# A change to a kernel

A Trainium2 kernel in raw Bass. Each change is traced through the code before it is run; then its result is given, and at the end why.

## The inputs

From the reference program:

~~~python
kernel_name = 'mk_gnn_ffn_d1_gnn_r32_94fe14'
~~~

The reference program's inputs, by name, type and shape:

~~~text
x: float32 [625, 512]
src: int32 [20000]
dst: int32 [20000]
L0_gnn_W: float32 [512, 512]
L0_gnn_b_w: float32 [512]
L0_gnn_a: float32 [1024]
L0_gnn_b_a: float32 []
L0_ffn_Wr: float32 [512, 8]
L0_ffn_br: float32 [8]
L0_ffn_W1: float32 [8, 512, 512]
L0_ffn_b1: float32 [8, 512]
L0_ffn_W2: float32 [8, 512, 512]
L0_ffn_b2: float32 [8, 512]
~~~

## The kernel

This version passes the check below. Parts that the changes do not touch are left out, as marked.

~~~python
from contextlib import ExitStack
import concourse.bass as bass
from concourse import mybir
F32 = mybir.dt.float32
BF16 = mybir.dt.bfloat16
I32 = mybir.dt.int32
U32 = mybir.dt.uint32
ALU = mybir.AluOpType
ACT = mybir.ActivationFunctionType
AX_X = mybir.AxisListType.X
N = 625
D = 512
E = 20000
NE = 8
NB = 5
BP = N // NB
KB = D // 128
EPS = 1e-5
SLOPE = 0.2
MAX_W = 3e38
MIN_DEN = 1e-38
CH = 128
NCH = -(-E // CH)
TAIL = E - (NCH - 1) * CH
HC = (NCH - 1) // 2
# ... lines 26 to 28 left out
GN = 100
GC = GN // STEP
NG = -(-N // GN)
NP = NG * GN
GW = GN * NB
# ... lines 34 to 39 stand in the diff
CAP = 128
ROUNDS = -(-N // CAP)
ROW = D + 5
GATE, TOK, MEAN, VAR, RSTD = D, D + 1, D + 2, D + 3, D + 4
HH = D // 2 + 1
FAR = 65536.0
BASE = 4096.0
NO_TOKEN = 1 << 20
WBUF = 4
def gnn_ffn(nc, x, src, dst, w_gnn, b_w, a, b_a, w_r, b_r, w1, b1, w2, b2, out):
    ctx = ExitStack()
    with ctx:
        def sb(name, shape, dt=F32):
            return ctx.enter_context(nc.sbuf_tensor(name, shape, dt))
        def sem(name):
            return ctx.enter_context(nc.semaphore(name))
        rows = sb("rows", [BP, NB, ROW])
        xn = sb("xn", [BP, NB, D])
        xnT = sb("xnT", [128, KB, N])
        hx = sb("hx", [BP, NB, D + 3])
        wexp_xsT = sb("wexp_xsT", [128, NB * NP])
# ... lines 61 to 74 stand in the diff
        b1_row = sb("b1_row", [NE * KB, 128])
        b1T = sb("b1T", [128, NE * KB])
        w1_sb = sb("w1_sb", [128, WBUF, KB, D])
        w2_sb = sb("w2_sb", [128, WBUF, KB, D])
# ... lines 79 to 88 left out
        key_f = sb("key_f", [128, 2, 2, CH])
# ... lines 90 to 92 left out
        key_d = sb("key_d", [128, 2, NCH, 2], BF16)
# ... lines 94 to 100 left out
        ones_f = sb("ones_f", [128, 128])
        ones_b = sb("ones_b", [128, 128], BF16)
        zeros_b = sb("zeros_b", [128, 512], BF16)
        ident = sb("ident", [128, 128])
        lower = sb("lower", [BP, BP], BF16)
        bad = sb("bad", [128, 1])
        flags = sb("flags", [1, 2], I32)
        stats = sb("stats", [BP, 2, 6])
        mv = sb("mv", [BP, NB, 2])
# ... lines 110 to 118 stand in the diff
        raw = sb("raw", [BP, NB, NE])
        lg = sb("lg", [BP, NB, NE])
# ... lines 121 to 131 left out
        slot_i = sb("slot_i", [BP, NB], I32)
        novr = sb("novr", [BP, 1])
        xs_dram = nc.dram_tensor("xs_dram", [NE * CAP, ROW], F32, kind="Internal").ap()
# ... lines 135 to 145 stand in the diff
        gen_bank = pb[4]
        agg_bank = [(pb[6], pb[7]), (pb[5], pb[0])]
        turn2_bank = [pb[1], pb[2]]
        logit_bank, rank_bank = pb[3], pb[4]
        over_sum = pb[3][0:1, 64:65]
        xsT_bank = [pb[1], pb[2]]
        l1_bank = [(pb[3], pb[4]), (pb[5], pb[6])]
        l2_bank = [pb[7], pb[0]]
# ... lines 154 to 162 stand in the diff
        fill_made = sem("fill_made")
        fill_stored = sem("fill_stored")
        pool_chain = sem("pool_chain")
        ones_made = sem("ones_made")
        consts_made = sem("consts_made")
        dve_chain = sem("dve_chain")
        keys_made = sem("keys_made")
# ... lines 170 to 176 stand in the diff
        rstd_ready = sem("rstd_ready")
        xn_turned = sem("xn_turned")
        xnT_ready = sem("xnT_ready")
# ... lines 180 to 198 stand in the diff
        onehots_made = sem("onehots_made")
        onehots_free = sem("onehots_free")
        counts_done = sem("counts_done")
        wt_done = sem("wt_done")
        gen_made = sem("gen_made")
# ... lines 204 to 214 stand in the diff
        over_flag = sem("over_flag")
        slots_ready = sem("slots_ready")
# ... lines 217 to 230 left out
        y_ready = sem("y_ready")
        out_written = sem("out_written")
# ... lines 233 to 244 stand in the diff
                    sp.wait_ge(l2_done, n - WBUF + 1)
                sp.dma_start(w1_sb[:, e % WBUF, :, :],
                             w1[e].rearrange("(k p) f -> p k f", p=128)).then_inc(w_loaded[e], 16)
                sp.dma_start(w2_sb[:, e % WBUF, :, :],
                             w2[e].rearrange("(k p) f -> p k f", p=128)).then_inc(w_loaded[e], 16)
            def load_slots(r):
                sp.wait_ge(rows_scattered, (r + 1) * (16 * NB))
                for e in range(NE):
                    sp.dma_start(xs[:, e, :], xs_dram[e * CAP:(e + 1) * CAP, :]).then_inc(xs_loaded[e], 16)
            for e in range(WBUF):
                load_weights(0, e)
            sp.wait_ge(wt_done, NG)
            sp.dma_start(b2_bc, b2.partition_broadcast(128)).then_inc(b2_loaded, 16)
# ... lines 258 to 260 left out
            sp.wait_ge(over_flag, 1)
# ... lines 262 to 271 left out
        def _(pool):
            chain = [0]
            def link(ins):
                chain[0] += 1
                ins.then_inc(pool_chain, 1)
                pool.wait_ge(pool_chain, chain[0])
            nc.gpsimd.memset(edge_i[:, 0, :, :], -1).then_inc(edges_padded, 1)
            nc.gpsimd.memset(edge_i[:, 1, :, :], N - 1).then_inc(edges_padded, 1)
            nc.gpsimd.memset(ones_f[:, :], 1.0).then_inc(ones_made, 1)
            link(nc.gpsimd.memset(ident[:, :], 0.0))
            nc.gpsimd.affine_select(out=ident[:, :], in_=ident[:, :], compare_op=ALU.not_equal, fill=1.0,
                                    base=0, pattern=[[-1, 128]], channel_multiplier=1).then_inc(consts_made, 1)
            nc.gpsimd.iota(iota_b[:, :], pattern=[[1, CH]], base=0, channel_multiplier=0,
# ... lines 285 to 309 stand in the diff
            nc.gpsimd.iota(iota_g[:, :], pattern=[[1, GW]], base=0, channel_multiplier=0,
                           allow_small_or_imprecise_dtypes=True)
# ... lines 312 to 321 stand in the diff
                pool.wait_ge(slots_ready, r * NB + b + 1)
                pool.sem_inc(pool_gate, 1)
                pool.indirect_dma_start(
                    out=xs_dram, out_offset=bass.IndirectOffsetOnAxis(ap=slot_i[:, b:b + 1].bitcast(U32), axis=0),
                    in_=rows[:, b, :], in_offset=None, bounds_check=slot_bound,
                    oob_is_err=False).then_inc(rows_scattered, 16)
            def scatter_out(r):
                for e in range(NE):
                    pool.wait_ge(y_ready, r * NE + e + 1)
                    pool.sem_inc(pool_gate, 1)
                    pool.indirect_dma_start(
                        out=out, out_offset=bass.IndirectOffsetOnAxis(ap=xs[:, e, TOK:TOK + 1].bitcast(U32), axis=0),
# ... lines 334 to 343 stand in the diff
            pool.wait_ge(over_flag, 1)
            more = pool.value_load(flags[0:1, 1:2])
            with pool.If(more != 0):
# ... lines 347 to 349 left out
                    scatter_out(r)
                    pool.wait_ge(out_written, r * (16 * NE) + 16 * NE)
# ... lines 352 to 400 stand in the diff
                               turn2_bank[b % 2][:, 0:KB * BP].rearrange("p (k n) -> p k n", k=KB)).then_inc(xn2T_ready, 1)
            def gate(b):
                act.wait_ge(shift_ready, b + 1)
                nc.scalar.activation(gate_e[:, b, :], shifted[:, b, :], ACT.Exp,
                                     accum_out=gsum[:, b:b + 1]).then_inc(gates_exp, 1)
# ... lines 406 to 437 left out
        def _(dve):
            chain = [0]
            def link(ins):
                chain[0] += 1
                ins.then_inc(dve_chain, 1)
                dve.wait_ge(dve_chain, chain[0])
            def make_keys():
                live = slice(0, HC + 1)
                dve.wait_ge(edges_loaded, 4 * 16)
                link(nc.vector.tensor_copy(edge_f[live, :, :, :], edge_i[live, :, :, :]))
                srcf, dstf, hi = edge_f[live, 0, :, :], edge_f[live, 1, :, :], hi_f[live, :, :]
                link(nc.vector.tensor_scalar(hi, srcf, float(BP), None, ALU.is_ge))
                for k in range(2, NB):
                    link(nc.vector.scalar_tensor_tensor(hi, srcf, float(BP * k), hi, ALU.is_ge, ALU.add))
# ... lines 452 to 487 stand in the diff
                    dve.wait_ge(onehots_free, q - RB + 1)
                to = ring[:, (q % RB) * BAT:(q % RB) * BAT + n, :]
                for s, c0, w in ((0, 0, CH), (1, CH, WC)):
                    shape = [128, n, w // 2, 2]
                    ins = nc.vector.tensor_tensor(
                        to[:, :, c0:c0 + w].rearrange("p c (w t) -> p c w t", t=2),
                        iota_b[:, 0:w].rearrange("p (w t) -> p w t", t=2).unsqueeze(1).to_broadcast(shape),
                        key_d[:, s, q * BAT:q * BAT + n, :].unsqueeze(2).to_broadcast(shape), ALU.is_equal)
                ins.then_inc(onehots_made, 1)
            def weigh(g, ready, ps, done):
                at = bass.ds(g * GN, GN)
                dve.wait_ge(*ready)
                nc.vector.scalar_tensor_tensor(wt[:, :, at], wexp[:, :, at], MAX_W,
                                               ps[0:BP, 0:GW].rearrange("p (n k) -> p k n", k=NB),
# ... lines 502 to 557 stand in the diff
                    with dve.Fori(0, NCH) as c:
                        dve.wait_ge(gen_used, g * NCH + c + 1)
                        nc.vector.tensor_scalar(gen_a[:, :], iota_b[:, :], keyT[:, 0, bass.ds(c, 1)], None, ALU.is_equal)
                        nc.vector.tensor_scalar(gen_b[:, :], iota_g[:, :], keyT[:, 1, bass.ds(c, 1)], None,
                                                ALU.is_equal).then_inc(gen_made, 1)
# ... lines 563 to 568 stand in the diff
                link(nc.vector.tensor_scalar(den[:, b % 2, 0:1], pc[0:BP, HH:HH + 1], MIN_DEN, None, ALU.max))
                link(nc.vector.reciprocal(den[:, b % 2, 1:2], den[:, b % 2, 0:1]))
                nc.vector.scalar_tensor_tensor(rows[:, b, 0:HH], pa[0:BP, 0:HH], den[:, b % 2, 1:2], rows[:, b, 0:HH],
                                               ALU.mult, ALU.add)
                nc.vector.scalar_tensor_tensor(rows[:, b, HH:D], pc[0:BP, 0:D - HH], den[:, b % 2, 1:2],
                                               rows[:, b, HH:D], ALU.mult, ALU.add).then_inc(x2_ready, 1)
                dve.wait_ge(x2_ready, b + 1)
                link(nc.vector.bn_stats(stats[:, b % 2, :], rows[:, b, 0:D]))
                nc.vector.bn_aggr(rows[:, b, MEAN:MEAN + 2], stats[:, b % 2, :]).then_inc(var_ready, 1)
            def choose(b):
                dve.wait_ge(logits_done, b + 1)
                dve.wait_ge(var_ready, NB + b + 1)
                link(nc.vector.scalar_tensor_tensor(raw[:, b, :], minus_wr[:, :], rows[:, b, MEAN:MEAN + 1],
                                                    logit_bank[0:BP, b * NE:(b + 1) * NE], ALU.mult, ALU.add))
                dve.wait_ge(rstd_ready, NB + b + 1)
# ... lines 584 to 591 left out
                nc.vector.tensor_scalar(shifted[:, b, :], lg[:, b, :], mx[:, b:b + 1], None,
                                        ALU.subtract).then_inc(shift_ready, 1)
            def find_slot(b):
# ... lines 595 to 598 left out
                link(nc.vector.tensor_tensor_reduce(out=prod[:, b, :], in0=rank_bank[0:BP, b * NE:(b + 1) * NE],
                                                    in1=hot[:, b, :], scale=1.0, scalar=BASE, op0=ALU.mult, op1=ALU.add,
                                                    accum_out=rank[:, b:b + 1]))
                link(nc.vector.tensor_scalar(over[:, b:b + 1], rank[:, b:b + 1], BASE + CAP, FAR, ALU.is_ge, ALU.mult))
# ... lines 603 to 609 stand in the diff
                if b >= 1:
                    find_slot(b - 1)
                choose(b)
            find_slot(NB - 1)
            nc.vector.tensor_reduce(novr[:, :], over[:, :], AX_X, ALU.add).then_inc(over_made, 1)
            dve.wait_ge(over_summed, 1)
            nc.vector.tensor_copy(flags[0:1, 1:2], over_sum).then_inc(over_flag, 1)
            def round_dve(r, step):
# ... lines 618 to 620 left out
                def normalise(e):
# ... lines 622 to 624 left out
                    nc.vector.tensor_scalar(xs_n[:, e % 2, :], xs[:, e, 0:D], xs[:, e, MEAN:MEAN + 1],
                                            xs[:, e, RSTD:RSTD + 1], ALU.subtract, ALU.mult).then_inc(xs_n_ready, 1)
# ... lines 627 to 657 left out
            with dve.If(more != 0):
                with dve.Fori(1, ROUNDS) as r:
                    dve.wait_ge(rows_scattered, r * (16 * NB))
                    nc.vector.tensor_scalar(rank[:, :], rank[:, :], -float(CAP), None, ALU.add).then_inc(round_chain, 1)
                    dve.wait_ge(round_chain, r * 4 - 3)
                    nc.vector.tensor_scalar(over[:, :], rank[:, :], BASE + CAP, FAR, ALU.is_ge, ALU.mult).then_inc(round_chain, 1)
                    nc.vector.scalar_tensor_tensor(under[:, :], rank[:, :], BASE, emin[:, :], ALU.is_lt,
                                                   ALU.mult).then_inc(round_chain, 1)
                    dve.wait_ge(round_chain, r * 4 - 1)
                    nc.vector.scalar_tensor_tensor(over[:, :], under[:, :], -FAR, over[:, :], ALU.mult,
                                                   ALU.add).then_inc(round_chain, 1)
                    dve.wait_ge(round_chain, r * 4)
                    nc.vector.tensor_tensor(over[:, :], over[:, :], emin[:, :], ALU.add).then_inc(slot_chain, 1)
                    dve.wait_ge(slot_chain, r)
                    nc.vector.tensor_tensor(slot_i[:, :], over[:, :], rank[:, :], ALU.add).then_inc(slots_ready, NB)
# ... lines 673 to 683 stand in the diff
                if b >= 2:
                    pe.wait_ge(xnT_ready, b - 1)
                for k in range(KB):
# ... lines 687 to 729 stand in the diff
            def count(c):
                s, q = c % RING, c // BAT
                if c % BAT == 0:
# ... lines 733 to 736 left out
                for g in range(g0, g1 + 1):
# ... lines 738 to 740 left out
                    ins = nc.tensor.matmul(count_bank[g][:, c0 - g * GW:c1 - g * GW], ring[:, s, 0:CH],
                                           ring[:, s, CH + c0 - lo:CH + c1 - lo], start=g not in opened, stop=False,
                                           skip_group_check=True)
                    opened.add(g)
                    if g == g0 and (c == NCH - 1 or (lo + STEP * NB) // GW > g0 >= 0 and lo >= 0):
                        ins.then_inc(counts_done, 1)
                        if g1 == g0 and c % BAT == BAT - 1:
# ... lines 748 to 763 stand in the diff
                pe.wait_ge(wt_done, NG)
                with pe.Fori(0, NG) as g:
                    pe.wait_ge(gen_wt, g * 2 + 1)
                    nc.tensor.matmul(gen_bank[:, :], zeros_b[:, 0:128], zeros_b[:, :], start=True, stop=False,
                                     skip_group_check=True)
                    with pe.Fori(0, NCH) as c:
                        pe.wait_ge(gen_made, g * NCH + c + 1)
                        nc.tensor.matmul(gen_bank[:, 0:GW], gen_a[:, :], gen_b[:, :], start=False, stop=False,
                                         skip_group_check=True).then_inc(gen_used, 1)
# ... lines 773 to 789 stand in the diff
                    pe.wait_ge(wt_done, NG)
                if b >= 2:
                    pe.wait_ge(xn2T_ready, b - 1)
                for k in range(KB):
                    last = nc.tensor.transpose(turn2_bank[b % 2][:, k * BP:(k + 1) * BP], rows[:, b, k * 128:(k + 1) * 128],
                                               ident[0:BP, 0:BP])
                last.then_inc(xn2_turned, 1)
            def route(b):
# ... lines 798 to 800 left out
                for k in range(KB):
                    last = nc.tensor.matmul(logit_bank[0:BP, b * NE:(b + 1) * NE], xnT[:, k, b * BP:(b + 1) * BP],
                                            wr_sb[:, k, :], start=(k == 0), stop=(k == KB - 1))
                last.then_inc(logits_done, 1)
            def order(b):
# ... lines 806 to 808 left out
                to = rank_bank[0:BP, b * NE:(b + 1) * NE]
# ... lines 810 to 818 stand in the diff
                        route(b - 1)
# ... lines 820 to 827 left out
            nc.tensor.matmul(over_sum, novr[:, :], ones_f[0:BP, 0:1], start=True, stop=True).then_inc(over_summed, 1)
# ... lines 829 to 897 left out
~~~

## The check

Each version is built for the chip and then run in the instruction-level simulator with its race detector on. The run must end, and the outputs must be finite and agree with the reference within bounds. A version can fail by a data race, a semaphore race, a deadlock, NaN or inf, wrong values, a read of memory that it has not written, or a refusal by the build. The simulator fills memory that was never written with NaN and refuses most reads of bytes that still belong to an earlier tile. The race detector takes semaphore waits and drains, with what follows from them, as order. Queue order serves between TensorE's matmuls and transposes, except in the row-tile case below; on another engine it does not order a compute instruction's write after an earlier compute instruction's read, whatever the distance. It also counts as data races, when nothing orders them, two engines on one PSUM bank and 32-partition quadrant, reads included; two matmuls from different row tiles of one tiling mode into one bank and quadrant; and two Pool instructions in which different Q7 cores both read or both write the same 16 partitions, the cores being counted from each operand's start partition. A wait on an engine's compute instruction covers its earlier compute instructions. Most reads of SBUF or PSUM bytes last written under another tensor's name are refused, padding included.

## Change 1, to the kernel above

~~~diff
--- before.py
+++ after.py
@@ -34,6 +34,10 @@
 WC = WIN * NB
 BAT = 5
 NBAT = -(-NCH // BAT)
+LATE_H = (24, 46)
+EARLY_AGG = (114,) * NB
+SMALL_AFTER = 12
+WEIGH = {q: g for g, q in enumerate((22, 23, 25, 27, 29))}
 RB = 16
 RING = RB * BAT
 OHW = CH + WC
@@ -61,14 +65,13 @@
         wexp = wexp_xsT[0:BP, :].rearrange("p (k n) -> p k n", k=NB)
         wt_fill = sb("wt_fill", [128, NB * NP])
         fill = wt_fill[:, 0:ROW]
-        a_row = wt_fill[0:1, ROW:ROW + 3 * D].rearrange("p (t n) -> p t n", t=3)
         wt = wt_fill[0:BP, :].rearrange("p (k n) -> p k n", k=NB)
-        e2_diag = sb("e2_diag", [BP, 2 * N])
-        e2 = e2_diag[:, :].rearrange("p (s n) -> p s n", s=2)
-        diag = e2_diag[:, 0:N].rearrange("p (k n) -> p k n", k=NB)
+        diag = sb("diag", [BP, NB, BP])
+        sd_low = sb("sd_low", [BP, N])
         wg = sb("wg", [128, KB, D + 2])
         a_bc = sb("a_bc", [128, 2, D])
-        bw_bc = sb("bw_bc", [128, D + 2])
+        bw_bc = sb("bw_bc", [128, D])
+        c_src = sb("c_src", [128, 2])
         ba_bc = sb("ba_bc", [128, 1])
         wr_sb = sb("wr_sb", [128, KB, NE])
         br_bc = sb("br_bc", [BP, NE])
@@ -110,9 +113,12 @@
         rstd1 = sb("rstd1", [BP, NB])
         vare = sb("vare", [BP, NB])
         minus_half = sb("minus_half", [BP, 1])
-        junk = wexp_xsT[:, 0:D]
-        junk_p = wt_fill[:, ROW + 3 * D:ROW + 5 * D].rearrange("p (t n) -> p t n", t=2)
+        junk = wexp_xsT[:, 0:(KB - 1) * 2 * D].rearrange("p (t n) -> p t n", n=D)
+        junk_p = wt_fill[:, ROW:ROW + 3 * D].rearrange("p (t n) -> p t n", t=3)
+        shift1 = sb("shift1", [BP, NB])
+        warm = sb("warm", [BP, 1])
         s_low = sb("s_low", [BP, NB])
+        s_rest = sb("s_rest", [BP, NB])
         minus_wr = sb("minus_wr", [BP, NE])
         den = sb("den", [BP, 2, 2])
         first_slot = sb("first_slot", [BP, NE])
@@ -135,11 +141,10 @@
         pb = [ctx.enter_context(nc.psum_tensor(f"pb{i}", [128, 512], F32)) for i in range(8)]
         turn_bank = [pb[6], pb[7]]
         key_bank = pb[5]
-        spread_bank = [pb[0], pb[1], pb[2]]
-        bad_sum = pb[4][0:1, 0:1]
+        bad_sum = pb[4][0:1, 40:41]
         b1_ps = pb[4][:, 0:NE * KB]
         wr_ps = pb[4][0:BP, 64:64 + NE]
-        h_bank = [(pb[0], pb[1]), (pb[2], pb[3])]
+        h_bank = [pb[1], pb[2], pb[3]]
         sdst_bank = pb[6]
         sdst_last = pb[7][:, 0:BP]
         count_bank = [pb[4], pb[5], pb[0], pb[1], pb[2], pb[3], pb[4]]
@@ -154,9 +159,10 @@
         x_loaded = [sem(f"x_loaded{b}") for b in range(NB)]
         edges_loaded = sem("edges_loaded")
         edges_padded = sem("edges_padded")
-        wg_loaded = [sem(f"wg_loaded{k}") for k in range(KB)]
+        wg_loaded = [sem(f"wg_loaded{k}") for k in range(2)]
         a_loaded = sem("a_loaded")
         ba_loaded = sem("ba_loaded")
+        bw_loaded = sem("bw_loaded")
         small_loaded = sem("small_loaded")
         b2_loaded = sem("b2_loaded")
         w_loaded = [sem(f"w_loaded{e}") for e in range(NE)]
@@ -170,7 +176,6 @@
         keys_turned = sem("keys_turned")
         keys_copied = sem("keys_copied")
         bad_made = sem("bad_made")
-        bad_summed = sem("bad_summed")
         bad_flag = sem("bad_flag")
         xn_ready = sem("xn_ready")
         var_ready = sem("var_ready")
@@ -180,19 +185,22 @@
         sdst_done = sem("sdst_done")
         diag_ready = sem("diag_ready")
         s_low_ready = sem("s_low_ready")
-        spread_done = sem("spread_done")
-        spread_copied = sem("spread_copied")
+        c_summed = sem("c_summed")
+        relu_z = sem("relu_z")
+        leaky_even = sem("leaky_even")
+        leaky_odd = sem("leaky_odd")
+        h_biased = sem("h_biased")
+        sd_low_ready = sem("sd_low_ready")
         wa_pool = sem("wa_pool")
         wa_ready = sem("wa_ready")
         minus_wr_ready = sem("minus_wr_ready")
-        wr_summed = sem("wr_summed")
+        small_summed = sem("small_summed")
         x2_ready = sem("x2_ready")
         shift_ready = sem("shift_ready")
         logits_done = sem("logits_done")
         hot_ready = sem("hot_ready")
         ranks_done = sem("ranks_done")
         gates_exp = sem("gates_exp")
-        exp_done = sem("exp_done")
         wexp_ready = sem("wexp_ready")
         h_done = sem("h_done")
         h_copied = sem("h_copied")
@@ -204,11 +212,11 @@
         gen_used = sem("gen_used")
         gen_counted = sem("gen_counted")
         gen_wt = sem("gen_wt")
+        first_redone = sem("first_redone")
         agg_done = sem("agg_done")
         agg_used = sem("agg_used")
         xn2_turned = sem("xn2_turned")
         xn2T_ready = sem("xn2T_ready")
-        b1_turned = sem("b1_turned")
         b1T_ready = sem("b1T_ready")
         over_made = sem("over_made")
         over_summed = sem("over_summed")
@@ -233,12 +241,25 @@
         block = ctx.enter_context(nc.Block())
         def rows_of(t, b, w=D):
             return t[b * BP:(b + 1) * BP, 0:w]
+        HALVES = [(0, 0), (1, 0)] + [(b, 1) for b in range(NB)] + [(b, 0) for b in range(2, NB)]
+        def copies(b, t):
+            return HALVES.index((b, t)) + 1
         @block.sync
         def _(sp):
             for b in range(NB):
                 sp.dma_start(rows[:, b, 0:D], rows_of(x, b)).then_inc(x_loaded[b], 16)
-            for k in range(KB):
-                sp.dma_start(wg[:, k, 0:D], w_gnn[k * 128:(k + 1) * 128, :]).then_inc(wg_loaded[k], 16)
+            sp.dma_start(a_bc[:, :, :], a.rearrange("(t n) -> t n", t=2).partition_broadcast(128)).then_inc(a_loaded, 16)
+            for k in range(2):
+                sp.dma_start(wg[:, 2 * k:2 * k + 2, 0:D],
+                             w_gnn[k * 256:(k + 1) * 256, :].rearrange("(k p) n -> p k n", p=128)).then_inc(wg_loaded[k], 16)
+            sp.dma_start(bw_bc[:, :], b_w.partition_broadcast(128)).then_inc(bw_loaded, 16)
+            sp.dma_start(ba_bc[:, :], b_a.partition_broadcast(128)).then_inc(ba_loaded, 16)
+            sp.dma_start(wr_sb[:, :, :], w_r.rearrange("(k p) n -> p k n", p=128)).then_inc(small_loaded, 16)
+            sp.dma_start(br_bc[:, :], b_r.partition_broadcast(BP)).then_inc(small_loaded, 16)
+            sp.dma_start(b1_row[:, :], b1.rearrange("e (k p) -> (e k) p", p=128)).then_inc(small_loaded, 16)
+            sp.wait_ge(fill_made, 1)
+            sp.dma_start(xs_dram.rearrange("(e p) r -> p e r", p=CAP),
+                         fill[:, :].unsqueeze(1).to_broadcast([128, NE, ROW])).then_inc(fill_stored, 16)
             def load_weights(r, e):
                 n = r * NE + e
                 if not (isinstance(n, int) and n < WBUF):
@@ -285,25 +306,49 @@
                            allow_small_or_imprecise_dtypes=True)
             nc.gpsimd.iota(shift[:, :], pattern=[[STEP * NB, NCH]], base=-BEFORE * NB, channel_multiplier=0,
                            allow_small_or_imprecise_dtypes=True).then_inc(consts_made, 1)
-            def inv_std(b, which, var, to):
-                pool.wait_ge(var_ready, which * NB + b + 1)
-                link(nc.gpsimd.tensor_scalar(vare[:, b:b + 1], var, EPS, None, ALU.add))
-                nc.gpsimd.tensor_tensor(to, vare[:, b:b + 1], minus_half[:, :], ALU.pow).then_inc(rstd_ready, 1)
             link(nc.gpsimd.memset(minus_half[:, :], -0.5))
-            for b in range(NB):
-                inv_std(b, 0, mv[:, b, 1:2], rstd1[:, b:b + 1])
-            pool.wait_ge(spread_copied, 1)
-            pool.wait_ge(wg_loaded[KB - 1], 16)
+            link(nc.gpsimd.memset(fill[:, :], 0.0))
+            nc.gpsimd.memset(fill[:, TOK:TOK + 1].bitcast(I32), NO_TOKEN).then_inc(fill_made, 1)
+            for b0, b1 in ((0, 1), (1, 3), (3, 5)):
+                pool.wait_ge(var_ready, b1)
+                nb = b1 - b0
+                nc.gpsimd.tensor_scalar(shift1[:, b0:b1], mv[:, b0:b1, 0], -1.0, None, ALU.mult)
+                link(nc.gpsimd.tensor_scalar(vare[:, b0:b1], mv[:, b0:b1, 1], EPS, None, ALU.add))
+                link(nc.gpsimd.tensor_tensor(rstd1[:, b0:b1], vare[:, b0:b1], minus_half[:, :].to_broadcast([BP, nb]),
+                                             ALU.pow))
+                nc.gpsimd.tensor_tensor(shift1[:, b0:b1], shift1[:, b0:b1], rstd1[:, b0:b1],
+                                        ALU.mult).then_inc(rstd_ready, nb)
+            pool.wait_ge(a_loaded, 16)
+            pool.wait_ge(wg_loaded[1], 16)
             for t in range(2):
                 nc.gpsimd.tensor_tensor(junk_p[:, t, :], wg[:, KB - 1, 0:D], a_bc[:, t, :], ALU.mult).then_inc(wa_pool, 1)
+            link(nc.gpsimd.tensor_tensor(junk_p[:, 2, :], a_bc[:, 0, :], a_bc[:, 1, :], ALU.add))
+            pool.wait_ge(bw_loaded, 16)
+            nc.gpsimd.tensor_tensor(junk_p[:, 2, :], junk_p[:, 2, :], bw_bc[:, :], ALU.mult).then_inc(wa_pool, 1)
+            nc.gpsimd.memset(hx[:, :, D + 2:D + 3], 1.0).then_inc(consts_made, 1)
+            pool.wait_ge(ba_loaded, 16)
+            pool.wait_ge(c_summed, 1)
+            link(nc.gpsimd.tensor_tensor(c_src[:, 1:2], c_src[:, 0:1], ba_bc[:, :], ALU.add))
+            def add_bias(k, t):
+                at = slice(0, HH) if t == 0 else slice(HH, D)
+                pool.wait_ge(h_copied, copies(k, t))
+                nc.gpsimd.tensor_tensor(hx[:, k, at], hx[:, k, at], bw_bc[0:BP, at], ALU.add).then_inc(h_biased, 1)
+            for k in range(NB):
+                pool.wait_ge(h_copied, copies(k, 1))
+                link(nc.gpsimd.tensor_tensor(hx[:, k, D + 1:D + 2], hx[:, k, D + 1:D + 2], c_src[0:BP, 1:2], ALU.add))
+                nc.gpsimd.tensor_scalar(s_low[:, k:k + 1], hx[:, k, D + 1:D + 2], SLOPE, None, ALU.mult)
+                nc.gpsimd.tensor_scalar(s_rest[:, k:k + 1], hx[:, k, D + 1:D + 2], 1.0 - SLOPE, None,
+                                        ALU.mult).then_inc(s_low_ready, 1)
+                add_bias(k, 1)
             nc.gpsimd.memset(zeros_b[:, :], 0.0)
             nc.gpsimd.memset(ones_b[:, :], 1.0).then_inc(consts_made, 1)
-            nc.gpsimd.memset(wexp[:, :, N:NP], 0.0)
-            nc.gpsimd.memset(hx[:, :, D + 2:D + 3], 1.0).then_inc(consts_made, 1)
-            nc.gpsimd.memset(fill[:, :], 0.0).then_inc(pool_chain, 1)
-            chain[0] += 1
-            pool.wait_ge(pool_chain, chain[0])
-            nc.gpsimd.memset(fill[:, TOK:TOK + 1].bitcast(I32), NO_TOKEN).then_inc(fill_made, 1)
+            nc.gpsimd.memset(wexp[:, :, N:NP], 0.0).then_inc(consts_made, 1)
+            for k in range(0, NB, 2):
+                pool.wait_ge(relu_z, k + 1)
+                pool.wait_ge(sd_low_ready, 1)
+                nc.gpsimd.tensor_tensor(wexp[:, k, 0:N], wexp[:, k, 0:N], sd_low[:, :], ALU.add).then_inc(leaky_even, 1)
+            for k in range(NB):
+                add_bias(k, 0)
             nc.gpsimd.iota(rows[:, :, TOK:TOK + 1].bitcast(I32), pattern=[[BP, NB], [0, 1]], base=0, channel_multiplier=1)
             nc.gpsimd.iota(first_slot[:, :], pattern=[[CAP, NE]], base=-int(BASE), channel_multiplier=0,
                            allow_small_or_imprecise_dtypes=True)
@@ -312,10 +357,11 @@
             link(nc.gpsimd.memset(lower[:, :], 1.0))
             nc.gpsimd.affine_select(out=lower[:, :], in_=lower[:, :], compare_op=ALU.is_gt, fill=0.0,
                                     base=0, pattern=[[1, BP]], channel_multiplier=-1).then_inc(consts_made, 1)
-            for k in range(NB):
-                pool.wait_ge(h_copied, k + 1)
-                nc.gpsimd.tensor_scalar(s_low[:, k:k + 1], hx[:, k, D + 1:D + 2], SLOPE, None,
-                                        ALU.mult).then_inc(s_low_ready, 1)
+            def inv_std(b):
+                pool.wait_ge(var_ready, NB + b + 1)
+                link(nc.gpsimd.tensor_scalar(vare[:, b:b + 1], rows[:, b, VAR:VAR + 1], EPS, None, ALU.add))
+                nc.gpsimd.tensor_tensor(rows[:, b, RSTD:RSTD + 1], vare[:, b:b + 1], minus_half[:, :],
+                                        ALU.pow).then_inc(rstd_ready, 1)
             slot_bound = pool.to_reg(NE * CAP - 1)
             token_bound = pool.to_reg(N - 1)
             def scatter_rows(r, b):
@@ -334,10 +380,10 @@
                         in_=xs[:, e, 0:D], in_offset=None, bounds_check=token_bound,
                         oob_is_err=False).then_inc(out_written, 16)
             pool.wait_ge(fill_stored, 16)
-            inv_std(0, 1, rows[:, 0, VAR:VAR + 1], rows[:, 0, RSTD:RSTD + 1])
+            inv_std(0)
             for b in range(NB):
                 if b + 1 < NB:
-                    inv_std(b + 1, 1, rows[:, b + 1, VAR:VAR + 1], rows[:, b + 1, RSTD:RSTD + 1])
+                    inv_std(b + 1)
                 scatter_rows(0, b)
             scatter_out(0)
             pool.wait_ge(out_written, 16 * NE)
@@ -352,49 +398,71 @@
                 nc.gpsimd.engine_nop()
         @block.scalar
         def _(act):
-            act.dma_start(a_row[:, 0:2, :], a.rearrange("(o t n) -> o t n", o=1, t=2)).then_inc(a_loaded, 16)
-            act.dma_start(a_row[:, 2, :], b_w.unsqueeze(0)).then_inc(a_loaded, 16)
+            act.wait_ge(ones_made, 1)
+            nc.scalar.activation(warm[:, :], ones_f[0:BP, 0:1], ACT.Exp)
             act.wait_ge(edges_padded, 2)
             for s, t in enumerate((src, dst)):
                 act.dma_start(edge_i[0:HC, s, :, :],
                               t[0:2 * HC * CH].rearrange("(h p c) -> p h c", p=HC, c=CH)).then_inc(edges_loaded, 16)
                 act.dma_start(edge_i[HC:HC + 1, s, 1, 0:TAIL], t[2 * HC * CH:E].unsqueeze(0)).then_inc(edges_loaded, 16)
-            act.dma_start(ba_bc[:, :], b_a.partition_broadcast(128)).then_inc(ba_loaded, 16)
-            act.dma_start(wr_sb[:, :, :], w_r.rearrange("(k p) n -> p k n", p=128)).then_inc(small_loaded, 16)
-            act.dma_start(br_bc[:, :], b_r.partition_broadcast(BP)).then_inc(small_loaded, 16)
-            act.dma_start(b1_row[:, :], b1.rearrange("e (k p) -> (e k) p", p=128)).then_inc(small_loaded, 16)
-            act.wait_ge(spread_done, 1)
-            for t in range(2):
-                nc.scalar.copy(a_bc[:, t, :], spread_bank[t][:, :])
-            nc.scalar.copy(bw_bc[:, 0:D], spread_bank[2][:, :]).then_inc(spread_copied, 1)
-            for b in range(NB):
+            def normalise_block(b):
+                act.wait_ge(rstd_ready, b + 1)
+                nc.scalar.activation(xn[:, b, :], rows[:, b, 0:D], ACT.Identity, bias=shift1[:, b:b + 1],
+                                     scale=rstd1[:, b:b + 1]).then_inc(xn_ready, 1)
+            def copy_xnT(b):
                 act.wait_ge(xn_turned, b + 1)
                 nc.scalar.copy(xnT[:, :, b * BP:(b + 1) * BP],
                                turn_bank[b % 2][:, 0:KB * BP].rearrange("p (k n) -> p k n", k=KB)).then_inc(xnT_ready, 1)
-            for t in range(2):
-                act.wait_ge(wa_pool, t + 1)
-                nc.scalar.activation(junk_p[:, t, :], junk_p[:, t, :], ACT.Copy,
-                                     accum_out=wg[:, KB - 1, D + t:D + t + 1]).then_inc(wa_ready, 1)
+            normalise_block(0)
+            for b in range(NB):
+                if b + 1 < NB:
+                    normalise_block(b + 1)
+                copy_xnT(b)
             act.wait_ge(keys_turned, 1)
             nc.scalar.copy(keyT[:, :, :], key_bank[:, 0:2 * NCH].rearrange("p (s c) -> p s c", s=2)).then_inc(keys_copied, 1)
-            act.wait_ge(b1_turned, 1)
-            nc.scalar.copy(b1T[:, :], b1_ps).then_inc(b1T_ready, 1)
-            act.wait_ge(fill_made, 1)
-            act.dma_start(xs_dram.rearrange("(e p) r -> p e r", p=CAP),
-                          fill[:, :].unsqueeze(1).to_broadcast([128, NE, ROW])).then_inc(fill_stored, 16)
+            def sum_products(t, to):
+                act.wait_ge(wa_pool, t + 1)
+                return nc.scalar.activation(junk_p[:, t, :], junk_p[:, t, :], ACT.Copy, accum_out=to)
+            def copy_h(i):
+                b, t = HALVES[i]
+                act.wait_ge(h_done, i + 1)
+                at = slice(t * HH, (t + 1) * HH)
+                nc.scalar.copy(hx[:, b, at], h_bank[i % 3][0:BP, 0:HH]).then_inc(h_copied, 1)
+            def relu_08z(k):
+                act.wait_ge(s_low_ready, k + 1)
+                nc.scalar.activation(wexp[:, k, 0:N], sd_low[:, :], ACT.Relu, bias=s_rest[:, k:k + 1],
+                                     scale=(1.0 - SLOPE) / SLOPE).then_inc(relu_z, 1)
+            def exp_leaky(k):
+                act.wait_ge(leaky_odd if k % 2 else leaky_even, k // 2 + 1)
+                nc.scalar.activation(wexp[:, k, 0:N], wexp[:, k, 0:N], ACT.Exp, bias=s_low[:, k:k + 1]).then_inc(wexp_ready, 1)
+            copy_h(0)
+            for t in range(2):
+                sum_products(t, wg[:, KB - 1, D + t:D + t + 1]).then_inc(wa_ready, 1)
+            copy_h(1)
+            sum_products(2, c_src[:, 0:1]).then_inc(c_summed, 1)
+            act.wait_ge(consts_made, 1)
+            for k in range(NB):
+                copy_h(2 + k)
+                act.wait_ge(h_copied, 3 + k)
+                nc.scalar.activation(diag[:, k, :], ident[0:BP, 0:BP], ACT.Copy,
+                                     scale=hx[:, k, D:D + 1]).then_inc(diag_ready, 1)
             act.wait_ge(sdst_done, 1)
-            n0 = 4 * BP
-            for k in range(NB):
-                act.wait_ge(s_low_ready, k + 1)
-                nc.scalar.activation(wexp[:, k, 0:n0], sdst_bank[0:BP, 0:n0], ACT.Exp, bias=hx[:, k, D + 1:D + 2])
-                nc.scalar.activation(wexp[:, k, n0:N], sdst_last[0:BP, :], ACT.Exp,
-                                     bias=hx[:, k, D + 1:D + 2]).then_inc(exp_done, 1)
-                if k >= 2:
-                    act.wait_ge(wexp_ready, k - 1)
-                nc.scalar.activation(e2[:, k % 2, 0:n0], sdst_bank[0:BP, 0:n0], ACT.Exp,
-                                     bias=s_low[:, k:k + 1], scale=SLOPE)
-                nc.scalar.activation(e2[:, k % 2, n0:N], sdst_last[0:BP, :], ACT.Exp,
-                                     bias=s_low[:, k:k + 1], scale=SLOPE).then_inc(exp_done, 1)
+            nc.scalar.activation(sd_low[:, 0:4 * BP], sdst_bank[0:BP, 0:4 * BP], ACT.Copy, scale=SLOPE)
+            nc.scalar.activation(sd_low[:, 4 * BP:N], sdst_last[0:BP, :], ACT.Copy, scale=SLOPE).then_inc(sd_low_ready, 1)
+            act.wait_ge(sd_low_ready, 1)
+            relu_08z(0)
+            relu_08z(1)
+            copy_h(7)
+            relu_08z(2)
+            exp_leaky(1)
+            relu_08z(3)
+            copy_h(8)
+            exp_leaky(0)
+            relu_08z(4)
+            exp_leaky(3)
+            exp_leaky(2)
+            exp_leaky(4)
+            copy_h(9)
             def copy_x2T(b):
                 act.wait_ge(xn2_turned, b + 1)
                 nc.scalar.copy(xnT[:, :, b * BP:(b + 1) * BP],
@@ -452,36 +520,25 @@
                 nc.vector.scalar_tensor_tensor(key_f[live, 0, :, :], hi, -float(BP), srcf, ALU.mult, ALU.add)
                 nc.vector.scalar_tensor_tensor(key_f[live, 1, :, :], dstf, float(NB), hi, ALU.mult,
                                                ALU.add).then_inc(keys_made, 1)
-            def dot_a(row, t, to):
-                link(nc.vector.tensor_tensor_reduce(out=junk[:, :], in0=row, in1=a_bc[:, t, :], scale=1.0, scalar=0.0,
-                                                    op0=ALU.mult, op1=ALU.add, accum_out=to))
-            def normalise_block(b):
-                dve.wait_ge(rstd_ready, b + 1)
-                nc.vector.tensor_scalar(xn[:, b, :], rows[:, b, 0:D], mv[:, b, 0:1], rstd1[:, b:b + 1], ALU.subtract,
-                                        ALU.mult).then_inc(xn_ready, 1)
             for b in range(NB):
                 dve.wait_ge(x_loaded[b], 16)
                 link(nc.vector.bn_stats(stats[:, b % 2, :], rows[:, b, 0:D]))
                 nc.vector.bn_aggr(mv[:, b, :], stats[:, b % 2, :]).then_inc(var_ready, 1)
-                if b >= 1:
-                    normalise_block(b - 1)
-            normalise_block(NB - 1)
-            dve.wait_ge(spread_copied, 1)
+            make_keys()
+            dve.wait_ge(a_loaded, 16)
             for k in range(KB - 1):
-                dve.wait_ge(wg_loaded[k], 16)
+                dve.wait_ge(wg_loaded[k // 2], 16)
                 for t in range(2):
-                    dot_a(wg[:, k, 0:D], t, wg[:, k, D + t:D + t + 1])
-            dve.sem_inc(wa_ready, 1)
-            make_keys()
-            for t in range(2):
-                dot_a(bw_bc[:, 0:D], t, bw_bc[:, D + t:D + t + 1])
-            dve.wait_ge(ba_loaded, 16)
-            link(nc.vector.tensor_tensor(bw_bc[:, D + 1:D + 2], bw_bc[:, D + 1:D + 2], ba_bc[:, :], ALU.add))
+                    ins = nc.vector.tensor_tensor_reduce(out=junk[:, 2 * k + t, :], in0=wg[:, k, 0:D], in1=a_bc[:, t, :],
+                                                         scale=1.0, scalar=0.0, op0=ALU.mult, op1=ALU.add,
+                                                         accum_out=wg[:, k, D + t:D + t + 1])
+            ins.then_inc(wa_ready, 1)
             dve.wait_ge(keys_copied, 1)
             dve.wait_ge(consts_made, 2)
             link(nc.vector.tensor_tensor(keyrel[:, :], keyT[:, 1, :], shift[:, :], ALU.subtract))
             for s, t in enumerate((keyT[:, 0, :], keyrel[:, :])):
-                link(nc.vector.tensor_copy(key_d[:, s, :, :], t.unsqueeze(2).to_broadcast([128, NCH, 2])))
+                ins = nc.vector.tensor_copy(key_d[:, s, :, :], t.unsqueeze(2).to_broadcast([128, NCH, 2]))
+            link(ins)
             def onehots(q):
                 n = min(BAT, NCH - q * BAT)
                 if q >= RB:
@@ -502,56 +559,37 @@
                                                ALU.min, ALU.mult).then_inc(done, 1)
             def weigh_band(g):
                 weigh(g, (counts_done, g + 1), count_bank[g], wt_done)
-            def whole_exp(k):
-                dve.wait_ge(exp_done, 2 * (k + 1))
-                nc.vector.tensor_tensor(wexp[:, k, 0:N], wexp[:, k, 0:N], e2[:, k % 2, :],
-                                        ALU.max).then_inc(wexp_ready, 1)
-            def keep_h(k):
-                dve.wait_ge(h_done, k + 1)
-                for t in range(2):
-                    at = slice(t * HH, (t + 1) * HH)
-                    last = nc.vector.tensor_tensor(hx[:, k, at], h_bank[k % 2][t][0:BP, 0:HH], bw_bc[0:BP, at], ALU.add)
-                last.then_inc(h_copied, 1)
-            KEEP = {2: 0, 7: 1, 12: 2}
             for q in range(RB):
                 onehots(q)
-                if q in KEEP:
-                    keep_h(KEEP[q])
+                if q == SMALL_AFTER:
+                    dve.wait_ge(small_summed, 1)
+                    nc.vector.tensor_copy(flags[0:1, 0:1], bad_sum).then_inc(bad_flag, 1)
+                    nc.vector.tensor_copy(b1T[:, :], b1_ps).then_inc(b1T_ready, 1)
+                    nc.vector.tensor_scalar(minus_wr[:, :], wr_ps, -1.0, None, ALU.mult).then_inc(minus_wr_ready, 1)
                 if q == 0:
                     link(nc.vector.tensor_scalar(clipped[:, :], keyrel[:, :], 0.0, float(WC - 1), ALU.max, ALU.min))
                     link(nc.vector.tensor_tensor(clipped[:, :], clipped[:, :], keyrel[:, :], ALU.not_equal))
                     nc.vector.tensor_reduce(bad[:, :], clipped[:, :], AX_X, ALU.add).then_inc(bad_made, 1)
-                if q == RB - 1:
-                    dve.wait_ge(bad_summed, 1)
-                    dve.wait_ge(wr_summed, 1)
-                    nc.vector.tensor_copy(flags[0:1, 0:1], bad_sum).then_inc(bad_flag, 1)
-                    nc.vector.tensor_scalar(minus_wr[:, :], wr_ps, -1.0, None, ALU.mult).then_inc(minus_wr_ready, 1)
-            for k in range(NB):
-                if k >= 3:
-                    keep_h(k)
-                dve.wait_ge(h_copied, k + 1)
-                nc.vector.tensor_scalar(diag[:, k, :], ident[0:BP, 0:BP], hx[:, k, D:D + 1], None,
-                                        ALU.mult).then_inc(diag_ready, 1)
-            q = RB
-            for k in range(NB):
-                for _ in range(2):
-                    onehots(q)
-                    q += 1
-                whole_exp(k)
-            dve.wait_ge(consts_made, 4)
-            dve.wait_ge(fill_stored, 16)
-            dve.wait_ge(wexp_ready, NB)
-            for g in range(NG - 1):
+            for q in range(RB, NBAT):
+                if q - RB in (0, 1):
+                    k = 2 * (q - RB) + 1
+                    dve.wait_ge(relu_z, k + 1)
+                    dve.wait_ge(sd_low_ready, 1)
+                    nc.vector.tensor_tensor(wexp[:, k, 0:N], wexp[:, k, 0:N], sd_low[:, :], ALU.add).then_inc(leaky_odd, 1)
+                onehots(q)
+                if q in WEIGH:
+                    if WEIGH[q] == 0:
+                        dve.wait_ge(consts_made, 5)
+                        dve.wait_ge(fill_stored, 16)
+                        dve.wait_ge(wexp_ready, NB)
+                    weigh_band(WEIGH[q])
+            for g in range(len(WEIGH), NG):
                 weigh_band(g)
-                if q < NBAT:
-                    onehots(q)
-                    q += 1
-            weigh_band(NG - 1)
             dve.wait_ge(bad_flag, 1)
             outside = dve.value_load(flags[0:1, 0:1])
             with dve.If(outside != 0):
                 dve.wait_ge(wt_done, NG)
-                dve.wait_ge(consts_made, 5)
+                dve.wait_ge(consts_made, 6)
                 dve.sem_inc(gen_used, 1)
                 dve.sem_inc(gen_wt, 1)
                 with dve.Fori(0, NG) as g:
@@ -563,6 +601,7 @@
                     weigh(g, (gen_counted, g + 1), gen_bank, gen_wt)
                     nc.vector.tensor_scalar(keyT[:, 1, :], keyT[:, 1, :], -float(GW), None, ALU.add).then_inc(gen_wt, 1)
                     dve.wait_ge(gen_wt, g * 2 + 3)
+                dve.wait_ge(first_redone, NB)
             def add_gnn(b):
                 pa, pc = agg_bank[b % 2]
                 dve.wait_ge(agg_done, b + 1)
@@ -603,7 +642,7 @@
                 nc.vector.scalar_tensor_tensor(slot_i[:, b:b + 1], rank[:, b:b + 1], emin[:, b:b + 1], over[:, b:b + 1],
                                                ALU.add, ALU.add).then_inc(slots_ready, 1)
             dve.wait_ge(small_loaded, 48)
-            dve.wait_ge(consts_made, 5)
+            dve.wait_ge(consts_made, 6)
             dve.wait_ge(minus_wr_ready, 1)
             for b in range(NB):
                 add_gnn(b)
@@ -673,11 +712,6 @@
                     round_dve(r, b2_added)
         @block.tensor
         def _(pe):
-            pe.wait_ge(ones_made, 1)
-            pe.wait_ge(a_loaded, 32)
-            for t in range(3):
-                last = nc.tensor.matmul(spread_bank[t][:, :], ones_f[0:1, :], a_row[:, t, :], start=True, stop=True)
-            last.then_inc(spread_done, 1)
             pe.wait_ge(consts_made, 1)
             for b in range(NB):
                 pe.wait_ge(xn_ready, b + 1)
@@ -687,43 +721,52 @@
                     last = nc.tensor.transpose(turn_bank[b % 2][:, k * BP:(k + 1) * BP], xn[:, b, k * 128:(k + 1) * 128],
                                                ident[0:BP, 0:BP])
                 last.then_inc(xn_turned, 1)
+            pe.wait_ge(keys_made, 1)
+            for s in range(2):
+                for h in range(2):
+                    last = nc.tensor.transpose(key_bank[:, s * NCH + h * HC:s * NCH + h * HC + HC + h],
+                                               key_f[0:HC + h, s, h, :], ident[0:HC + h, 0:HC + h])
+            last.then_inc(keys_turned, 1)
+            def project(i):
+                b, t = HALVES[i]
+                if i >= 3:
+                    pe.wait_ge(h_copied, i - 2)
+                if i < NB:
+                    pe.wait_ge(xnT_ready, b + 1)
+                for k in range(KB):
+                    if i == 0:
+                        pe.wait_ge(wg_loaded[k // 2], 16)
+                    if i == 2 and k == 0:
+                        pe.wait_ge(wa_ready, 3)
+                    last = nc.tensor.matmul(h_bank[i % 3][0:BP, 0:HH], xnT[:, k, b * BP:(b + 1) * BP],
+                                            wg[:, k, t * HH:(t + 1) * HH], start=(k == 0), stop=(k == KB - 1))
+                last.then_inc(h_done, 1)
+            def repeat_sdst():
+                for k in range(NB):
+                    pe.wait_ge(diag_ready, k + 1)
+                    to = sdst_bank[0:BP, k * BP:(k + 1) * BP] if k < 4 else sdst_last[0:BP, :]
+                    last = nc.tensor.matmul(to, ones_f[0:BP, 0:BP], diag[:, k, :], start=True, stop=True)
+                last.then_inc(sdst_done, 1)
+            for i in range(7):
+                project(i)
             pe.wait_ge(small_loaded, 48)
-            nc.tensor.transpose(b1_ps, b1_row[:, :], ident[0:NE * KB, 0:NE * KB]).then_inc(b1_turned, 1)
-            def project(b):
-                if b >= 2:
-                    pe.wait_ge(h_copied, b - 1)
-                for t in range(2):
-                    to, at = h_bank[b % 2][t][0:BP, 0:HH], slice(t * HH, (t + 1) * HH)
-                    for k in range(KB):
-                        last = nc.tensor.matmul(to, xnT[:, k, b * BP:(b + 1) * BP], wg[:, k, at], start=(k == 0),
-                                                stop=(k == KB - 1))
-                last.then_inc(h_done, 1)
-            pe.wait_ge(spread_copied, 1)
-            pe.wait_ge(wa_ready, 3)
-            for b in range(NB):
-                pe.wait_ge(xnT_ready, b + 1)
-                project(b)
-                if b == 0:
-                    pe.wait_ge(keys_made, 1)
-                    for s in range(2):
-                        for h in range(2):
-                            last = nc.tensor.transpose(key_bank[:, s * NCH + h * HC:s * NCH + h * HC + HC + h],
-                                                       key_f[0:HC + h, s, h, :], ident[0:HC + h, 0:HC + h])
-                    last.then_inc(keys_turned, 1)
-            pe.wait_ge(b1T_ready, 1)
+            nc.tensor.transpose(b1_ps, b1_row[:, :], ident[0:NE * KB, 0:NE * KB])
             pe.wait_ge(bad_made, 1)
-            nc.tensor.matmul(bad_sum, bad[:, :], ones_f[:, 0:1], start=True, stop=True).then_inc(bad_summed, 1)
+            nc.tensor.matmul(bad_sum, bad[:, :], ones_f[:, 0:1], start=True, stop=True, skip_group_check=True)
             for k in range(KB):
                 last = nc.tensor.matmul(wr_ps, ones_f[:, 0:BP], wr_sb[:, k, :], start=(k == 0), stop=(k == KB - 1),
                                         skip_group_check=True)
-            last.then_inc(wr_summed, 1)
+            last.then_inc(small_summed, 1)
+            repeat_sdst()
+            project(7)
             def opens_bank(g):
                 if g < 2:
                     pe.wait_ge(bad_flag, 1)
+                    pe.wait_ge(b1T_ready, 1)
                     pe.wait_ge(minus_wr_ready, 1)
                     pe.wait_ge(keys_copied, 1)
                 elif g < NG - 1:
-                    pe.wait_ge(h_copied, NB)
+                    pe.wait_ge(h_copied, len(HALVES))
                 else:
                     pe.wait_ge(wt_done, 1)
             opened = set()
@@ -748,16 +791,31 @@
                             pe.sem_inc(onehots_free, 1)
                     elif g == g1 and c % BAT == BAT - 1:
                         ins.then_inc(onehots_free, 1)
-            def repeat_sdst():
-                for k in range(NB):
-                    pe.wait_ge(diag_ready, k + 1)
-                    to = sdst_bank[0:BP, k * BP:(k + 1) * BP] if k < 4 else sdst_last[0:BP, :]
-                    last = nc.tensor.matmul(to, ones_f[0:BP, 0:BP], diag[:, k, :], start=True, stop=True)
-                last.then_inc(sdst_done, 1)
+            def aggregate(b, k):
+                if k == 0:
+                    pe.wait_ge(wt_done, min(-(-BP * (b + 1) // GN), NG))
+                    if b == 0:
+                        pe.wait_ge(consts_made, 3)
+                        pe.wait_ge(sd_low_ready, 1)
+                    if b >= 2:
+                        pe.wait_ge(x2_ready, b - 1)
+                if b == 0:
+                    pe.wait_ge(h_biased, NB + k + 1)
+                last = multiply(b, k)
+                if k == NB - 1:
+                    last.then_inc(agg_done, 1)
+            def multiply(b, k):
+                pa, pc = agg_bank[b % 2]
+                lhs = wt[:, k, b * BP:(b + 1) * BP]
+                nc.tensor.matmul(pa[0:BP, 0:HH], lhs, hx[:, k, 0:HH], start=(k == 0), stop=(k == NB - 1))
+                return nc.tensor.matmul(pc[0:BP, 0:HH + 1], lhs, hx[:, k, HH:2 * HH + 1], start=(k == 0), stop=(k == NB - 1))
             for c in range(NCH):
-                if c == BAT:
-                    repeat_sdst()
                 count(c)
+                if c in LATE_H:
+                    project(8 + LATE_H.index(c))
+                for i, at in enumerate(EARLY_AGG):
+                    if at == c:
+                        aggregate(i // NB, i % NB)
             pe.wait_ge(bad_flag, 1)
             outside = pe.value_load(flags[0:1, 0:1])
             with pe.If(outside != 0):
@@ -773,17 +831,8 @@
                     nc.tensor.matmul(gen_bank[:, :], zeros_b[:, 0:128], zeros_b[:, :], start=False, stop=True,
                                      skip_group_check=True).then_inc(gen_counted, 1)
                 pe.wait_ge(gen_wt, NG * 2 + 1)
-            def aggregate(b, k):
-                if k == 0:
-                    pe.wait_ge(wt_done, min(-(-BP * (b + 1) // GN), NG))
-                    if b >= 2:
-                        pe.wait_ge(x2_ready, b - 1)
-                pa, pc = agg_bank[b % 2]
-                lhs = wt[:, k, b * BP:(b + 1) * BP]
-                nc.tensor.matmul(pa[0:BP, 0:HH], lhs, hx[:, k, 0:HH], start=(k == 0), stop=(k == NB - 1))
-                last = nc.tensor.matmul(pc[0:BP, 0:HH + 1], lhs, hx[:, k, HH:2 * HH + 1], start=(k == 0), stop=(k == NB - 1))
-                if k == NB - 1:
-                    last.then_inc(agg_done, 1)
+                for k in range(NB):
+                    multiply(0, k).then_inc(first_redone, 1)
             def turn2(b):
                 pe.wait_ge(x2_ready, b + 1)
                 if b == 0:
@@ -810,9 +859,11 @@
                 for t in range(b):
                     nc.tensor.matmul(to, ones_b[0:BP, 0:BP], hot[:, t, :], start=(t == 0), stop=False)
                 nc.tensor.matmul(to, lower[:, :], hot[:, b, :], start=(b == 0), stop=True).then_inc(ranks_done, 1)
-            pe.wait_ge(consts_made, 5)
+            pe.wait_ge(consts_made, 6)
             for b in range(NB):
                 for k in range(NB):
+                    if b * NB + k < len(EARLY_AGG):
+                        continue
                     if b >= 1 and k == 2:
                         turn2(b - 1)
                     if b >= 1 and k == 4:
~~~

### Trace

1. The diff, in order.
- Constants: `LATE_H = (24, 46)`, `EARLY_AGG` (five times 114), `SMALL_AFTER = 12`, `WEIGH`.
- Buffers: own `diag` and `sd_low` replace `e2_diag`; `c_src`, `shift1`, `s_rest` and `warm` are new; `junk` has six rows in `wexp_xsT`, `junk_p` three in `wt_fill`.
- Banks: `h_bank` is a ring pb1, pb2, pb3; `bad_sum` moves to pb4 column 40.
- Semaphores: `wg_loaded` is halved, `small_summed`, `relu_z`, `leaky_even`, `leaky_odd`, `h_biased`, `first_redone` and others are added.
- SP: small loads and the `fill` store move here.
- Pool: batched rstd, `c_src`, biases, even leaky sums, reordered `consts_made`.
- ACT: normalise, h copies in `HALVES` order, diag, Relu/Exp.
- DVE: no h copies, weighs interleaved with one-hots.
- PE: ten half projections, block 0 aggregated inside the count loop, redone in the fallback.

2. SBUF growth. Removed: `e2_diag` 2*625*4 = 5000 bytes. Added: `diag` 2500, `sd_low` 2500 and some dozens of bytes. No sum is made.

3. Startup statistics. `rstd_ready` goes 1, 3, 5 for groups (0,1), (1,3), (3,5). ACT waits `b + 1`. `shift1` gets -mean unlinked, but the following `link` on `vare` waits for a later Pool instruction and so covers it; `rstd1` is linked before the product. ACT computes x*rstd - mean*rstd. Its read of `rows` follows the load through `x_loaded`, `var_ready` and `rstd_ready`. The local loop name `b1` in the Pool function hides the input only there; SP uses its own closure.

4. Does `project(5)` read `xnT` block 3 unguarded? `if i < NB` skips the wait for i = 5 (b=3) and i = 6 (b=4). But i = 5 waits `h_copied >= 3`, and ACT issues every `copy_xnT` before `copy_h(0)`. A wait on an ACT compute instruction covers its earlier compute instructions, so blocks 3 and 4 are ready.

5. h ring. `HALVES` is (0,0),(1,0),(0,1)...(4,1),(2,0),(3,0),(4,0). Project 3 reuses pb1 after `h_copied` 1; project 6 waits 4; project 9 waits 7. `copies(k,1)` is 3+k and `copies(4,0)` is 10. Columns are 0:257 and 257:514, so D and D+1 belong to the second half. Project 2 waits `wa_ready` 3: two from ACT, one from DVE's last product. All three are needed, whatever the order.

6. Scratch reuse. `junk` spans 3072 of 3500 columns of `wexp_xsT`. ACT's first Relu write there waits `s_low_ready`, which follows `h_copied` 3, which follows project 2 and hence `wa_ready` 3. Pool's padding memset has the same chain. `junk_p` is columns 517:2053 of `wt_fill`; `c_summed` is waited by Pool before `consts_made` 5, and DVE waits 5 and `fill_stored` before its first `wt` write. Neither alias races.

7. Constants count: ident 1, iotas 2, hx ones 3, ones_b 4, wexp padding 5, lower 6. PE's early aggregate waits 3, DVE's first weigh 5, the tail 6. Each matches its operands.

8. Attention arithmetic. `sd_low` = 0.2d. Relu with scale 4 and bias 0.8s gives max(0, 0.8(s+d)); adding 0.2d and Exp bias 0.2s gives exp(leaky(s+d)). `c_src` sums (a0+a1)*bw plus ba, the constant that the unbiased h lacks. Pool's linked update of column D+1 precedes both scalings. The Trainium skill's ScalarE page allows pointer bias and scale, which the new diag and Relu forms use.

9. Shared bytes of `hx`. ACT reads column D for diag while Pool writes D+1 and 257:512; these are disjoint. The ones column 514 is untouched by the copies.

10. pb4. The b1 transpose, `bad_sum` and the router sums occupy 0:32, 40 and 64:72. Each `start` clears bits, not data, as the Trainium skill's PSUM page says, and each earlier product is complete and never accumulated again. DVE reads all three after `small_summed`; opening counts then waits `bad_flag`, `b1T_ready`, `minus_wr_ready`. ACT no longer reads this bank.

11. Is there a cycle at the start of counting? DVE issues one-hots 0..12 without a free wait, then waits `small_summed`. PE reaches that after projects 0..6 and `bad_made`, which DVE gives at q=0. It closes.

12. ACT/Pool/DVE loop. ACT issues Relu 0, 1; DVE at q=16 needs `relu_z` 2 and gives `leaky_odd` 1; ACT's Relu 2, Exp 1, Relu 3 follow, so DVE at q=17 gets 4. Pool's k=0, 2, 4 need `relu_z` 1, 3, 5. Relu 4 follows Exp 0, which needs only `leaky_even` 1. `copy_h(8)` needs PE past c=24, q=4, long made. All five Exps then complete before DVE's q=22 wait.

13. Late projection 9 comes after `count(46)`. Opening bands 2..5 waits `h_copied` 10. Could count 46 open band 2 first? With advance `STEP * NB` the boundary is column 1000, and `lo + WC` decides it. STEP, BEFORE and WIN are in lines left out, so the exact chunk cannot be formed; no printed line shows a cycle. If band 2 opens later, `copy_h(9)` follows Exp 4 and releases it, while DVE can run to about q=24 on 9 frees, past the q=22 waits.

14. Early aggregate at c=114 waits `wt_done` 2, from weighs at q=22, 23. `onehots(23)` needs 8 frees and PE has at least 22 by then; bands 0 and 1 end near chunk 50. Banks pb6, pb7 were last read by ACT, covered by `sd_low_ready`. `h_biased` NB+k+1 gives both halves of block k. `wt` columns 0:125 lie in bands 0 and 1; later weighs write 200 up. Band 6 reuses pb4 after `wt_done` 1.

15. Block 1 uses pb5, pb0, waiting `wt_done` 3, which covers bands 1 and 2. Block 2 waits `x2_ready` 1 before pb6. The fallback redoes block 0 and DVE waits `first_redone` 5 before reading it.

16. Remaining same-engine hazards on DVE: `stats` slot reuse is separated by the intervening linked `bn_stats`. The two `key_d` copies write different halves and the last is linked. The six products have separate outputs.

17. Weighing: no race, missing writer or value error appears. The riskiest visible access is `project(5)`'s xnT read, closed by `h_copied` 3. The residual risk is a deadlock if the hidden window lets chunk 46 or an earlier one open band 2. The forecast is a pass.

Verdict before the run: it passes the check (chance of passing: 77 in 100).

### Result

The version passed the check.

## Why change 1 passed

A near version was refused by the build:

~~~text
ValueError: I-189: Engine Pool is invalid for TensorScalarPtr instruction. Must be DVE. A scalar_tensor_tensor runs only on the Vector engine (DVE), and the compiler refuses the program. Use nc.vector.scalar_tensor_tensor
  line 935, in kernel: gnn_ffn(nc, *args)
  line 289, in gnn_ffn: @block.gpsimd
  line 315, in _: nc.gpsimd.scalar_tensor_tensor(shift1[:, b0:b1], mv[:, b0:b1, 0], -1.0, rstd1[:, b0:b1], ALU.mult,
~~~

From that version to this one (the hunks that bear on the fault; 13 others are left out):

~~~diff
--- before.py
+++ after.py
@@ -310,9 +313,10 @@
                 pool.wait_ge(var_ready, b1)
                 nb = b1 - b0
+                nc.gpsimd.tensor_scalar(shift1[:, b0:b1], mv[:, b0:b1, 0], -1.0, None, ALU.mult)
                 link(nc.gpsimd.tensor_scalar(vare[:, b0:b1], mv[:, b0:b1, 1], EPS, None, ALU.add))
                 link(nc.gpsimd.tensor_tensor(rstd1[:, b0:b1], vare[:, b0:b1], minus_half[:, :].to_broadcast([BP, nb]),
                                              ALU.pow))
-                nc.gpsimd.scalar_tensor_tensor(shift1[:, b0:b1], mv[:, b0:b1, 0], -1.0, rstd1[:, b0:b1], ALU.mult,
-                                               ALU.mult).then_inc(rstd_ready, nb)
+                nc.gpsimd.tensor_tensor(shift1[:, b0:b1], shift1[:, b0:b1], rstd1[:, b0:b1],
+                                        ALU.mult).then_inc(rstd_ready, nb)
             pool.wait_ge(a_loaded, 16)
             pool.wait_ge(wg_loaded[1], 16)
~~~

The easiest place to break was the Pool's new `shift1`, which ACT adds as bias in `normalise_block`. It needs -mean times rstd, two operations on two tensors. The near version did this in one `nc.gpsimd.scalar_tensor_tensor(shift1[:, b0:b1], mv[:, b0:b1, 0], -1.0, rstd1[:, b0:b1], ...)`, and the build refused it: "Engine Pool is invalid for TensorScalarPtr instruction. Must be DVE". The rule comes from the message.

This version splits it into `nc.gpsimd.tensor_scalar(shift1[:, b0:b1], mv[:, b0:b1, 0], -1.0, None, ALU.mult)` and a `nc.gpsimd.tensor_tensor` with `rstd1`, both accepted on Pool. The split creates a write that is read back. The two linked instructions between them cover it: each `link` waits for a later Pool compute instruction, and the check says that such a wait covers earlier compute instructions. `rstd_ready` then rises by `nb` to 1, 3 and 5, against ACT's `b + 1`.

The near version stopped at the build, so its run shows nothing about the order or the values of the other lines; the 13 hunks left out are not printed here.

On a chip. No chip run of this version is shown, and a pass in the simulator leaves that open.

The trace in hindsight. The forecast was right. Step 3 decided the order around `shift1`, but no step asked whether the new Pool instructions are legal on that engine, which is the point where the near version failed. Recounted: frees at chunk 46 are 9, enough for q=24; `wt_done` is 2 for block 0 and 3 for block 1; `junk` takes 3072 of 3500 columns. Step 13 left open when band 2 opens, since STEP, BEFORE and WIN are left out, and step 14's "near chunk 50" rests on them too. The run ended, so band 2 did not open before `project(9)` in a way that deadlocks, and `wt_done` 2 arrived.

To carry over. When arithmetic moves to the Pool engine, check each instruction form for that engine before its ordering: `scalar_tensor_tensor` is refused there. If it is split in two, find the wait that covers the intermediate write.
